# A change to a kernel

A Trainium2 kernel in raw Bass. Each change is traced through the code before it is run; then its result is given, and at the end why.

## The inputs

From the reference program:

~~~python
kernel_name = 'mk_metaformer_d2_conv_nchw1024_r4_6d2b71'
~~~

The reference program's inputs, by name, type and shape:

~~~text
x: float32 [16, 256, 16, 16]
L0_conv_conv_w: float32 [8, 8]
L0_conv_conv_b: float32 [8]
L0_conv_gn_w: float32 [8]
L0_conv_gn_b: float32 [8]
L0_ffn_gate_w: float32 [8, 256]
L0_ffn_w1: float32 [8, 512, 256]
L0_ffn_w2: float32 [8, 256, 512]
L0_ffn_w3: float32 [8, 512, 256]
L1_conv_weight: float32 [256, 256]
L1_conv_bias: float32 [256, 1]
L1_ffn_gate_w: float32 [256, 8]
L1_ffn_gate_b: float32 [8]
L1_ffn_w1: float32 [8, 256, 1024]
L1_ffn_b1: float32 [8, 1024]
L1_ffn_w2: float32 [8, 1024, 256]
L1_ffn_b2: float32 [8, 256]
~~~

## The kernel

This version passes the check below. Parts that the changes do not touch are left out, as marked.

~~~python
from contextlib import ExitStack
import concourse.bass as bass
from concourse import mybir
ALU = mybir.AluOpType
ACT = mybir.ActivationFunctionType
AX = mybir.AxisListType
F32 = mybir.dt.float32
F16 = mybir.dt.float16
I32 = mybir.dt.int32
U32 = mybir.dt.uint32
P = 128
NB, C, HW = 16, 256, 16
L = HW * HW
KC = C // P
# ... lines 15 to 19 left out
E = 8
FH = (512, 1024)
TILE = 256
TILES = (2 * NB * L + E * TILE) // TILE
# ... lines 24 to 26 left out
def bass_metaformer(nc, x, conv_w, conv_b, gn_w, gn_b, gate0, w1, w2, w3, weight, bias,
                    gate1, gate1_b, v1, b1, v2, b2, out):
    ctx = ExitStack()
    with ctx:
        def sb(name, shape, dt=F32):
            return ctx.enter_context(nc.sbuf_tensor(name, shape, dt))
        def sem(name):
            return ctx.enter_context(nc.semaphore(name))
        def sem2(name):
            return [sem(f"{name}_{j}") for j in range(2)]
# ... lines 37 to 40 left out
        zb = bank[2:6]
        yb = bank[6]
        misc = bank[7]
        tok = sb("tok", [P, NT, C])
        region = sb("region", [P, 8192])
        wreg = sb("wreg", [P, 32768])
        line = region[:, 0:2048].rearrange("p (r k b l) -> p r k b l", r=2, k=KC, b=NB)
        sig = region[:, 2048:4096].rearrange("p (r k b l) -> p r k b l", r=2, k=KC, b=NB)
        rows = region[:, :].bitcast(F16).rearrange("p (t c) -> p t c", t=NT)
# ... lines 50 to 59 stand in the diff
        x_in = wreg[:, 16384:24576].rearrange("p (b k n) -> p b k n", b=NB, k=KC)
        w1_s = wreg[:, 0:8192].bitcast(F16).rearrange("p (e k s n) -> p e k s n", e=E, k=KC, s=2)
# ... lines 62 to 68 stand in the diff
        sig_mix = region[:, 6144:7168].rearrange("p (j k n) -> p j k n", j=2, k=KC)
        own = iter((region[:, a:b] for a, b in [(7168 + 64 * n, 7232 + 64 * n) for n in range(7)]))
        four = lambda v: v.rearrange("p (r k b) -> p r k b", r=2, k=KC)
        coef, a_gn, b_gn, soft, shift = (four(next(own)) for _ in range(5))
        ends = next(own)[:, 0:KC * NB].rearrange("p (k b) -> p k b", k=KC)
        soft_in = next(own)
        soft_t = region[0:64, 7616:7872].rearrange("p (a n) -> p a n", a=2)
        soft_s = region[0:64, 7872:7904].rearrange("p (a n) -> p a n", a=2)
        in_group = region[:, 7904:8032]
        conv_bd = region[:, 8032:8160]
# ... lines 79 to 83 left out
        small8 = region[0:CG, 8176:8176 + CG + 3]
        repeat8 = region[0:CG, 5120:5120 + P]
        small = region[:, 8160:8160 + CG + 5]
# ... lines 87 to 92 left out
            "p (j r s k n) -> p j r s k n", j=2, r=2, s=2, k=KC)
        conv1_nat = xn[:, 0].rearrange("p a c -> p (a c)").rearrange("p (q i) -> p q i", q=KC)
        gate0_nat = xt[0:E, 1].rearrange("p k n -> p (k n)")[:, 0:C]
        b1_nat = xt[0:64, 1].rearrange("p k n -> p (k n)")[:, C:C + P]
        gath0 = [[xn[:, 0], xn[:, 1], xt[:, 0], xt[:, 1]],
                 [wreg[:, 14336 + 512 * n:14848 + 512 * n].rearrange("p (a c) -> p a c", a=2) for n in range(4)]]
        gath1 = [wreg[:, 512 * n:512 * n + 512].rearrange("p (a c) -> p a c", a=2) for n in range(4)]
        quart = [v[:, j, h] for v in (xn, xt) for j in range(2) for h in range(2)]
# ... lines 101 to 106 stand in the diff
        lane_f, group_f = (by_choice(xn_all[:, 512 + 64 * q:576 + 64 * q]) for q in range(2))
        id_f = by_choice(xt_all[:, 960:1024])
        hot_group = xt_all[:, 0:8 * GROUPS].bitcast(F16).rearrange("p (b v n) -> p b v n", v=2, n=GROUPS)
        hot_one = xt_all[:, 8 * GROUPS:12 * GROUPS].bitcast(F16).rearrange("p (b n) -> p b n", n=GROUPS)
        pad_f, sum_f, to_f = (xn_all[:, 704 + GROUPS * q:704 + GROUPS * (q + 1)] for q in range(3))
        conv1_wt = sb("conv1_wt", [P, KC, C])
        gate_w = sb("gate_w", [P, 2, KC, E])
        gate_b = sb("gate_b", [P, E])
# ... lines 115 to 128 left out
        b1_t = sb("b1_t", [P, E, 8])
        peak = sb("peak", [P, E, 3])
# ... lines 131 to 139 left out
        step = sem("vector_step")
        consts = sem("consts")
        params = sem("params")
        x_loaded = [sem(f"x_loaded_{q}") for q in range(4)]
        x_turned, x_copied = sem2("x_turned"), sem2("x_copied")
        stats = sem("stats")
        var_ready, sd_ready = sem("var_ready"), sem("sd_ready")
        norm_order = {0: 1, 4: 2, 1: 3, 2: 4, 3: 5}
        xn_ready, xn_turned, xt_ready, xt_used = sem2("xn_ready"), sem2("xn_turned"), sem2("xt_ready"), sem2("xt_used")
        bd_ready, lines_ready, gates_psum, sig_ready = sem("bd_ready"), sem("lines_ready"), sem("gates_psum"), sem("sig_ready")
        signed, pool_mid, gated_by_pool = sem("signed"), sem("pool_mid"), sem("gated_by_pool")
        gated_mid, gn_stats = sem("gated_mid"), sem("gn_stats")
        logit_ready, logit_turned, logit_sub, logit_exp = sem("logit_ready"), sem("logit_turned"), sem("logit_sub"), sem("logit_exp")
        soft_ready, soft_turned, shift_ready, shift_psum = sem("soft_ready"), sem("soft_turned"), sem("shift_ready"), sem("shift_psum")
        mix_ready, mix_psum, mix_sig, mix_out = sem2("mix_ready"), sem2("mix_psum"), sem2("mix_sig"), sem2("mix_out")
        mix_turned, mix_added = sem2("mix_turned"), sem2("mix_added")
        fin_turned, fin_copied, fin_stored = sem2("fin_turned"), sem2("fin_copied"), sem2("fin_stored")
        def pairs(eng, body, first=0):
            body(first)
# ... lines 159 to 165 stand in the diff
            gates = sig[:, r, k, :, 0:HW].unsqueeze(3).to_broadcast([P, NB, HW, HW])
            return eng.tensor_tensor(image_rows(gated[:, r, k, :]), image_rows(g[:, k, :]), gates, ALU.mult)
        def gate_by_columns(eng, r, k):
            gates = sig[:, r, k, :, HW:2 * HW].unsqueeze(2).to_broadcast([P, NB, HW, HW])
            o = image_rows(gated[:, r, k, :])
            return eng.tensor_tensor(o, o, gates, ALU.mult)
        def free(eng, semaphore, count):
            if not isinstance(count, int) or count > 0:
                eng.wait_ge(semaphore, count)
        scratch = wreg[:, 32256:32768]
        nat_loaded, nat_turned, nat_copied, bias_loaded = sem("nat_loaded"), sem("nat_turned"), sem("nat_copied"), sem("bias_loaded")
        small_psum, small_ready = sem("small_psum"), sem("small_ready")
        gates_loaded = sem("gates_loaded")
        two = lambda name: [sem(f"{name}{f}") for f in range(2)]
        rows_hi, rows_ready = sem2("rows_hi"), sem2("rows_ready")
        logits_kept, exp_in, exp_out = sem2("logits_kept"), two("exp_in"), two("exp_out")
        hots_ready, counts_psum, moves_ready, rows_stored = two("hots_ready"), two("counts_psum"), two("moves_ready"), two("rows_stored")
        listed, list_taken = sem("listed"), sem("list_taken")
        fetches_copied, puts_copied = two("fetches_copied"), two("puts_copied")
        ids_listed = sem("ids_listed")
        y_used = [sem(f"y_used_{n}") for n in range(4)]
        y_gathered = [[sem(f"y_gathered_{n}") for n in range(4)], x_loaded]
# ... lines 188 to 194 stand in the diff
        v1_scaled, v1_lo, fac_ready = sem("v1_scaled"), sem("v1_lo"), two("fac_ready")
        xr_loaded, xc_ready = ([two(f"{name}{r}_") for r in range(2)] for name in ("xr_loaded", "xc_ready"))
        z_ready, silu_done, hid_ready, hi_ready, lo_ready = two("z_ready"), two("silu_done"), sem("hid_ready"), two("hi_ready"), two("lo_ready")
        y_ready, y_copied, y_free = two("y_ready"), two("y_copied"), two("y_free")
        bias_added, conv_added = sem2("bias_added"), sem2("conv_added")
        block = ctx.enter_context(nc.Block())
        @block.sync
        def _(sp):
            for q in range(4):
                sp.dma_start(x_in[:, 4 * q:4 * q + 4].rearrange("p b k n -> p (b k) n"),
                             x[4 * q:4 * q + 4].rearrange("b (k p) l -> p (b k) l", p=P)).then_inc(x_loaded[q], 16)
            sp.dma_start(conv1_nat, weight.rearrange("(q p) i -> p q i", p=P)).then_inc(nat_loaded, 16)
            sp.dma_start(gate0_nat, gate0).then_inc(nat_loaded, 16)
            sp.dma_start(b1_nat, b1.rearrange("e (c n) -> (e c) n", n=P)).then_inc(nat_loaded, 16)
            sp.dma_start(small8[:, 0:CG], conv_w.rearrange("o i -> i o"), allow_slow_non_contiguous=True).then_inc(params, 16)
            for c, v in enumerate((conv_b, gn_w, gn_b)):
                sp.dma_start(small8[:, CG + c:CG + c + 1], v.rearrange("(c a) -> c a", a=1)).then_inc(params, 16)
            sp.dma_start(gate_w[:, 1], gate1.rearrange("(k p) e -> p k e", p=P)).then_inc(gates_loaded, 16)
            def load_stage0(e, j, loaded):
                for m, w in enumerate((w1, w3)):
                    sp.dma_start(stage0[:, j, m].rearrange("p (c d) -> p c d", c=4),
                                 w[bass.ds(e, 1)].rearrange("a (c p) d -> p (a c) d", p=P)).then_inc(loaded[j], 16)
                sp.dma_start(stage0[:, j, 2].rearrange("p (c h) -> p c h", c=KC),
                             w2[bass.ds(e, 1)].rearrange("a (c p) h -> p (a c) h", p=P)).then_inc(loaded[j], 16)
            def load_stage1(e, j):
                sp.dma_start(stage1[:, j, 0].rearrange("p (c h) -> p c h", c=KC),
                             v1[bass.ds(e, 1)].rearrange("a (c p) h -> p (a c) h", p=P)).then_inc(stage_loaded[1][j], 16)
                sp.dma_start(stage1[:, j, 1].rearrange("p (c d) -> p c d", c=8),
                             v2[bass.ds(e, 1)].rearrange("a (c p) d -> p (a c) d", p=P)).then_inc(stage_loaded[1][j], 16)
            def store_rows(f, i):
                for j in range(2):
                    sp.wait_ge(rows_ready[j], HB * f + i + 1)
                sp.dma_start(rows_x[f][bass.ds(i * 4 * P, 4 * P)].rearrange("(t p) c -> p t c", p=P),
                             rows[:, bass.ds(4 * i, 4), :]).then_inc(rows_stored[f], 16)
            def load_outputs(f, i, side=0):
                by_token = rows_y[f][0:2 * NT * P].rearrange("(k t p) c -> p k t c", k=2, p=P)
                for q in range(4):
                    free(sp, y_used[q], HB * f + i - (1 - f))
                    sp.dma_start((gath0[side], gath1)[f][q],
                                 by_token[:, :, bass.ds(4 * i + q, 1), :].rearrange("p k t c -> p (k t) c")
# ... lines 235 to 237 left out
            with sp.Fori(0, HB // 2 - 1) as h:
                for j in range(2):
                    store_rows(0, 2 * h + j)
                    sp.wait_ge(peak_ready, 2 * h + j + 1)
                    load_stage0(2 * h + j + 2, j, scan0_loaded)
            for j in range(2):
                store_rows(0, HB - 2 + j)
                sp.wait_ge(peak_ready, E - 1 + j)
                load_stage0(j, j, stage_loaded[0])
            with sp.Fori(1, E // 2) as i:
                for j in range(2):
                    sp.wait_ge(w_turned, 6 * (2 * i + j - 1))
                    load_stage0(2 * i + j, j, stage_loaded[0])
            def turn_rows(f, n):
                for r in range(2):
# ... lines 253 to 272 stand in the diff
                    sp.wait_ge(by, e - 1)
                load_stage1(e, e % 2)
            for side in range(2):
                load_outputs(0, side, side)
            for h in range(1, 3):
                for side in range(2):
                    load_outputs(0, 2 * h + side, side)
                load_stage1(h + 1, (h + 1) % 2)
            load_outputs(0, HB - 2)
# ... lines 282 to 285 left out
            with sp.Fori(0, HB) as i:
                store_rows(1, i)
            total = turn_tiles(1)
            for r in range(2):
                sp.wait_ge(xc_ready[r][1], 16 * total + 32)
            sp.wait_ge(y_free[1], 32 * total + 16)
            pairs(sp, lambda i: load_outputs(1, i))
        CONSTS = 17
        @block.gpsimd
        def _(pool):
# ... lines 296 to 339 left out
            def after(n, waits):
                with pool.Fori(n, n + 1) as m:
                    waits(m)
            def spread_peaks(f):
                nc.gpsimd.partition_all_reduce(peak_all[:].rearrange("p e m -> p (e m)"), peak[:].rearrange("p e m -> p (e m)"),
                                               P, bass.bass_isa.ReduceOp.max).then_inc(peak_spread[f], 1)
            def feed_experts(f):
# ... lines 347 to 351 left out
                total = pool.value_load(bounds[0:1, E:E + 1], min_val=E, max_val=TILES)
# ... lines 353 to 355 left out
                pool.dma_start(to, bias_of.partition_broadcast(P)).then_inc(y_free[f], 16)
                def put(n):
                    pool.wait_ge(y_free[f], 32 * n + 16)
                    nc.gpsimd.tensor_copy(put_now[:], moves[:, bass.ds(2 * n, 2), 1]).then_inc(puts_copied[f], 1)
# ... lines 360 to 363 left out
                    for g_ in range(2):
                        nc.gpsimd.indirect_dma_start(rows_y[f], bass.IndirectOffsetOnAxis(ap=put_now[:, g_:g_ + 1], axis=0),
                                                     y_rows[:, g_, :], None).then_inc(y_free[f], 16)
                def fetch_next(n):
                    if not isinstance(n, int):
                        for r in range(2):
                            pool.wait_ge(xr_loaded[r][f], 16 * n + 16)
                    nc.gpsimd.tensor_copy(fetch_now[:], moves[:, bass.ds(2 * n, 2), 0]).then_inc(fetches_copied[f], 1)
                    after(n, lambda m: pool.wait_ge(fetches_copied[f], m + 1))
                    for r in range(2):
                        after(n, lambda m: pool.wait_ge(xc_ready[r][f], 16 * m + 16))
                        fetch(f, r, fetch_now[:, r:r + 1])
                fetch_next(0)
                with pool.Fori(0, total) as n:
                    fetch_next(n + 1)
                    put(n)
                def all_done(m):
                    for r in range(2):
                        pool.wait_ge(xr_loaded[r][f], 16 * m + 48)
# ... lines 383 to 389 stand in the diff
                nc.gpsimd.tensor_tensor(v1_s[:, e, :, 1, :], stage1_of(e)[:, 0].rearrange("p (c n) -> p c n", c=KC),
                                        v1_s[:, e, :, 0, :], ALU.subtract).then_inc(v1_lo, 1)
            def add_bias(i):
                for j in range(2):
                    pool.wait_ge(xn_ready[j], HB * 2 + i + 1)
                    t = tok[:, bass.ds(4 * i + 2 * j, UT), :]
                    nc.gpsimd.tensor_tensor(t, t, bias_rows[:].unsqueeze(1).to_broadcast([P, UT, C]), ALU.add
                                            ).then_inc(bias_added[j], 1)
            for f in range(2):
                feed_experts(f)
                if f == 0:
# ... lines 401 to 403 left out
                    for e in range(E // 2, E):
                        with pool.Fori(2 * e - E, 2 * e - E + 2) as i:
# ... lines 406 to 412 left out
        def _(pe):
            def norm_turn(s, i, j):
                pe.wait_ge(xn_ready[j], HB * s + i + 1)
                free(pe, xt_ready[j], HB * s + i)
                to = turn[j][:].rearrange("p (k n) -> p k n", k=KC)
                for k in range(KC):
                    for h in range(UT):
                        last = pe.transpose(to[:, k, h * P:(h + 1) * P], xn[:, j, h, k * P:(k + 1) * P], ident[:])
                last.then_inc(xn_turned[j], 1)
            def turn_images(i):
                for j in range(2):
                    pe.wait_ge(x_loaded[i // 2], 16)
                    free(pe, x_copied[j], i)
                    to = turn[j][:].rearrange("p (h c) -> p h c", h=UT)
                    for h in range(UT):
                        for k in range(KC):
                            last = pe.transpose(to[:, h, k * P:(k + 1) * P], x_in[:, 2 * i + j, k, h * P:(h + 1) * P], ident[:])
                    last.then_inc(x_turned[j], 1)
# ... lines 431 to 459 left out
            def mix_sums(i, j):
                pe.wait_ge(mix_ready[j], i + 1)
                free(pe, mix_sig[j], i)
                for k in range(KC):
                    for r in range(2):
                        u = 2 * i + j
                        last = pe.matmul(zb[j][:, k * L:(k + 1) * L], mix[:, j, r, k], gated[:, r, k, u * L:(u + 1) * L],
                                         start=(r == 0), stop=(r == 1))
                last.then_inc(mix_psum[j], 1)
            def turn_gated(i, j):
                pe.wait_ge(mix_out[j], i + 1)
                free(pe, mix_added[j], i)
                to = turn[j][:].rearrange("p (h c) -> p h c", h=UT)
                for h in range(UT):
                    for k in range(KC):
                        last = pe.transpose(to[:, h, k * P:(k + 1) * P], sig_mix[:, j, k, h * P:(h + 1) * P], ident[:])
                last.then_inc(mix_turned[j], 1)
# ... lines 477 to 483 left out
            def router(f, i, j):
                pe.wait_ge(xt_ready[j], HB * (2 * f + 1) + i + 1)
                free(pe, logits_kept[j], HB * f + i)
                for h in range(UT):
                    for k in range(KC):
                        last = pe.matmul(zb[j][:, h * E:(h + 1) * E], xt[:, j, k, h * P:(h + 1) * P],
                                         gate_w[:, f, k], start=(k == 0), stop=(k == KC - 1))
                last.then_inc(xt_used[j], 1)
            def routing(f):
# ... lines 493 to 510 left out
                with pe.Fori(1, HB - 1) as i:
                    lists(i)
                lists(HB - 1, stop=True)
            def stage_turns(i, j):
                e = 2 * i + j
                pe.wait_ge(stage_loaded[0][j], 48 * (i + 1))
                bank_free = lambda q: free(pe, w_lo[0], 6 * e + q - 5)
                for m in range(2):
                    for k in range(KC):
                        bank_free(2 * m + k)
                        for c in range(4):
                            last = pe.transpose(zb[2 * m + k][:, c * P:(c + 1) * P],
                                                stage0[:, j, m, c * C + k * P:c * C + (k + 1) * P], ident[:])
                        last.then_inc(w_turned, 1)
                for c in range(4):
                    if c % 2 == 0:
                        bank_free(4 + c // 2)
                    for k in range(KC):
                        last = pe.transpose(turn[c // 2][:, (c % 2) * C + k * P:(c % 2) * C + (k + 1) * P],
                                            stage0[:, j, 2, k * FH[0] + c * P:k * FH[0] + (c + 1) * P], ident[:])
                    if c % 2:
                        last.then_inc(w_turned, 1)
            PARTS = ((0, 0), (0, 1), (1, 0))
            def up(f, e, h, b):
                ws = (w1_s, w3_s) if f == 0 else (v1_s,)
                for c in (2 * h, 2 * h + 1):
                    for m, w in enumerate(ws):
                        z, at = (zb[c], m) if f == 0 else (zb[h], c % 2)
                        to = z[:, at * TILE:(at + 1) * TILE]
                        for k in range(KC):
                            for ws_, xs_ in PARTS:
                                last = pe.matmul(to, w[:, e, k, ws_, c * P:(c + 1) * P], x_cols[:, bass.ds(b, 1), :, xs_, k, :].rearrange("p j r n -> p (j r) n"),
                                                 start=(k == 0 and ws_ + xs_ == 0), stop=(k == KC - 1 and ws_ == 1))
                    if f == 0 or c % 2:
                        last.then_inc(z_ready[f], 1)
            def down(f, e, tile, h, halves):
                w = (w2_s, v2_s)[f]
                for c in (2 * h, 2 * h + 1):
                    if f == 0:
                        pe.wait_ge(hi_ready[0], 2 * halves * tile + c + 1)
                    elif c == 2 * h:
                        pe.wait_ge(lo_ready[1], halves * tile + h + 1)
                    for hs in range(2):
# ... lines 554 to 556 left out
                        for r, ws_ in ((0, 0), (0, 1), (1, 0), (1, 1)) if hs == 0 else ((0, 0), (1, 0)):
                            first = c == 0 and r == 0 and hs + ws_ == 0
                            end = c == 2 * halves - 1 and hs == 1
                            last = pe.matmul(yb[:, r * C:(r + 1) * C], lhs[:, c, r * P:(r + 1) * P], w[:, e, c, ws_, :],
                                             start=first, stop=end, skip_group_check=True)
                if h == halves - 1:
                    last.then_inc(y_ready[f], 1)
            def experts(f):
# ... lines 565 to 569 left out
                edges = [pe.value_load(bounds[0:1, e:e + 1], min_val=0, max_val=TILES) for e in range(E + 1)]
                for e in range(E):
                    with pe.Fori(edges[e], edges[e + 1]) as n:
                        for r in range(2):
                            pe.wait_ge(xc_ready[r][f], 16 * n + 16)
# ... lines 575 to 581 left out
            with pe.Fori(1, E // 2) as i:
# ... lines 583 to 585 left out
            def mix_channels(i, j):
                pe.wait_ge(xt_ready[j], HB * 2 + i + 1)
                free(pe, conv_added[j], i)
                for h in range(UT):
                    for k in range(KC):
                        last = pe.matmul(zb[j][:, h * C:(h + 1) * C], xt[:, j, k, h * P:(h + 1) * P], conv1_wt[:, k],
                                         start=(k == 0), stop=(k == KC - 1))
                last.then_inc(xt_used[j], 1)
# ... lines 594 to 600 left out
            with pe.Fori(1, HB - 1) as i:
# ... lines 602 to 607 left out
            def turn_result(i):
                for j in range(2):
                    for h in range(UT):
                        pe.wait_ge(y_used[2 * j + h], HB + i + 1)
                    free(pe, fin_copied[j], i)
                    to = turn[j][:].rearrange("p (k n) -> p k n", k=KC)
                    for k in range(KC):
                        for h in range(UT):
                            last = pe.transpose(to[:, k, h * P:(h + 1) * P], xn[:, j, h, k * P:(k + 1) * P], ident[:])
                    last.then_inc(fin_turned[j], 1)
            pairs(pe, turn_result)
        @block.scalar
        def _(act):
# ... lines 621 to 624 left out
            def copy_images(i):
                for j in range(2):
                    act.wait_ge(x_turned[j], i + 1)
                    act.activation(tok[:, bass.ds(4 * i + 2 * j, UT), :].rearrange("p h c -> p (h c)"),
# ... lines 629 to 633 left out
            act.activation(b1_t[:].rearrange("p e c -> p (e c)"), zb[1][:, 64:128], ACT.Copy).then_inc(nat_copied, 1)
# ... lines 635 to 637 left out
            with act.Fori(0, HB) as i:
                for j in range(2):
                    act.wait_ge(xn_turned[j], i + 1)
                    act.activation(g[:, :, bass.ds((2 * i + j) * L, L)], turn[j][:].rearrange("p (k n) -> p k n", k=KC),
# ... lines 642 to 651 left out
            def mix_gates(i):
                for j in range(2):
                    act.wait_ge(mix_psum[j], i + 1)
                    free(act, mix_turned[j], i)
                    for k in range(KC):
                        last = act.activation(sig_mix[:, j, k], zb[j][:, k * L:(k + 1) * L], ACT.Sigmoid,
                                              bias=shift[:, 1, k, bass.ds(2 * i + j, 1)])
                    last.then_inc(mix_sig[j], 1)
            pairs(act, mix_gates)
            def to_columns(s, i, j):
                act.wait_ge(xn_turned[j], HB * s + i + 1)
                free(act, xt_used[j], HB * (s - 1) + i)
                act.activation(xt[:, j].rearrange("p k n -> p (k n)"), turn[j][:], ACT.Copy).then_inc(xt_ready[j], 1)
            def route(f):
                deviation(2 * f + 1)
                def units(i):
                    for j in range(2):
                        act.wait_ge(xn_ready[j], HB * (2 * f + 1) + i + 1)
                        act.activation(rows[:, bass.ds(4 * i + 2 * j, UT), 0:C], xn[:, j], ACT.Copy, scale=XSCALE
                                       ).then_inc(rows_hi[j], 1)
                        to_columns(2 * f + 1, i, j)
                pairs(act, units)
                act.wait_ge(exp_in[f], 1)
                act.activation(ex, logits, ACT.Exp).then_inc(exp_out[f], 1)
                with act.Fori(0, HB) as i:
                    for b in range(8):
                        act.wait_ge(listed, 8 * HB * f + 8 * i + b + 1)
                        if b % 2 == 0:
# ... lines 680 to 696 stand in the diff
                    with act.Fori(edges[e], edges[e + 1]) as n:
                        for h in range(halves):
                            if f == 0:
                                for c in (2 * h, 2 * h + 1):
                                    act.wait_ge(z_ready[0], 2 * halves * n + c + 1)
                                    act.activation(gate_act[:, h, (c % 2) * TILE:(c % 2 + 1) * TILE], zb[c][:, 0:TILE], ACT.Silu,
                                                   scale=fac[:, 0, e:e + 1]).then_inc(silu_done[f], 1)
                                for c in (2 * h, 2 * h + 1):
                                    act.wait_ge(hid_ready, 2 * halves * n + c + 1)
                                    act.activation(hid_hi[:, c], hid[:, h, (c % 2) * TILE:(c % 2 + 1) * TILE], ACT.Copy
                                                   ).then_inc(hi_ready[f], 1)
                            else:
                                act.wait_ge(z_ready[1], halves * n + h + 1)
                                for c in range(2):
                                    last = act.activation(gate_act[:, h, c * TILE:(c + 1) * TILE], zb[h][:, c * TILE:(c + 1) * TILE],
                                                          ACT.Silu, bias=b1_t[:, e, 2 * h + c:2 * h + c + 1], scale=fac[:, 0, e:e + 1])
                                last.then_inc(silu_done[f], 1)
                        if f == 0:
                            act.wait_ge(y_ready[f], n + 1)
# ... lines 716 to 724 stand in the diff
                for j in range(2):
                    e = 2 * i + j
                    for q in range(6):
                        act.wait_ge(w_turned, 6 * e + q + 1)
                        m, k = divmod(q, 2)
                        to = ((w1_s, w3_s)[m][:, bass.ds(e, 1), k, 0, :].rearrange("p a n -> p (a n)") if m < 2 else
                              w2_s[:, bass.ds(e, 1), 2 * k:2 * k + 2, 0, :].rearrange("p a c n -> p (a c) n"))
                        src = zb[q][:] if m < 2 else turn[k][:].rearrange("p (c n) -> p c n", c=2)
                        act.activation(to, src, ACT.Copy, scale=scl[:, bass.ds(e, 1), m:m + 1].rearrange("p a b -> p (a b)")
                                       ).then_inc(w_hi[0], 1)
# ... lines 735 to 741 stand in the diff
                               scale=scl[:, e, m:m + 1]).then_inc(w_hi[1], 1)
            def scale_v1(e):
                stage = stage1_of(e)[:, 0]
                act.activation(stage, stage, ACT.Copy, scale=scl[:, e, 0:1]).then_inc(v1_scaled, 1)
            for e in range(E // 2):
                high1(e, 0)
                high1(e, 1)
                scale_v1(e)
            deviation(2)
            for i in range(HB):
                e = E // 2 + i // 2
                for j in range(2):
# ... lines 754 to 756 left out
                    elif j == 0:
# ... lines 758 to 762 left out
            def store_result(i):
                for j in range(2):
                    act.wait_ge(fin_turned[j], i + 1)
                    free(act, fin_stored[j], 16 * i)
                    act.activation(xt[:, j].rearrange("p k n -> p (k n)"), turn[j][:], ACT.Copy).then_inc(fin_copied[j], 1)
                for j in range(2):
                    act.wait_ge(fin_copied[j], i + 1)
                    act.dma_start(out[bass.ds(2 * i + j, 1)].rearrange("a (k p) l -> p (a k) l", p=P), xt[:, j]
# ... lines 771 to 775 left out
        def _(dve):
            done = [0]
            def chain(ins):
                done[0] += 1
                ins.then_inc(step, 1)
                dve.wait_ge(step, done[0])
# ... lines 782 to 797 left out
            def tile_stats(s, i, j):
                for h in range(UT):
                    t = 4 * i + 2 * j + h
                    dve.bn_stats(st[:, bass.ds(t, 1), :].rearrange("p a b -> p (a b)"),
                                 tok[:, bass.ds(t, 1), :].rearrange("p a b -> p (a b)")).then_inc(stats, 1)
            def norm(s, i, j):
                if s % 2:
                    free(dve, rows_ready[j], HB * (s // 2) + i)
                free(dve, xn_turned[j], HB * s + i)
                for h in range(UT):
                    t = 4 * i + 2 * j + h
                    last = dve.tensor_scalar(xn[:, j, h], tok[:, bass.ds(t, 1), :].rearrange("p a b -> p (a b)"),
                                             mean[:, bass.ds(t, 1)], rstd[:, bass.ds(t, 1)], ALU.subtract, ALU.mult)
                last.then_inc(xn_ready[j], 1)
            with dve.Fori(0, HB) as i:
# ... lines 813 to 827 left out
            for r, op in enumerate((ALU.add, ALU.max)):
                for k in range(KC):
                    v = g[:, k, :].rearrange("p (b h w) -> p b h w", b=NB, h=HW)
                    dve.tensor_reduce(line[:, r, k, :, 0:HW], v, AX.X, op).then_inc(lines_ready, 1)
                    dve.tensor_reduce(line[:, r, k, :, HW:2 * HW], v.rearrange("p b h w -> p b w h"), AX.X, op).then_inc(lines_ready, 1)
# ... lines 833 to 840 left out
            def maxima(k):
                return dve.tensor_reduce(ends[:, k], gated[:, 1, k, :].rearrange("p (b n) -> p b n", b=NB), AX.X, ALU.max)
# ... lines 843 to 845 left out
            for k in range(KC):
                last = dve.tensor_scalar(sig[:, 1, k, :, 0:HW], sig[:, 1, k, :, 0:HW], sign, None, ALU.mult)
            last.then_inc(signed, 1)
# ... lines 849 to 876 left out
            chain(dve.tensor_reduce(soft_s[:, 0, :], of_group(misc[0:64, 0:P]), AX.X, ALU.max))
# ... lines 878 to 880 left out
            chain(dve.tensor_reduce(soft_s[:, 0, :], of_group(soft_t[:, 1, :]), AX.X, ALU.add))
# ... lines 882 to 892 left out
            def masks(i, j):
                free(dve, mix_psum[j], i)
                for r in range(2):
                    for k in range(KC):
                        last = dve.tensor_scalar(mix[:, j, r, k], in_group[:], coef[:, r, k, bass.ds(2 * i + j, 1)],
                                                 None, ALU.mult)
                last.then_inc(mix_ready[j], 1)
            masks(0, 0)
            masks(0, 1)
            def gate_units(i, more):
                for j in range(2):
                    dve.wait_ge(mix_sig[j], i + 1)
                    dve.tensor_tensor(sig_mix[:, j], sig_mix[:, j], g[:, :, bass.ds((2 * i + j) * L, L)],
                                      ALU.mult).then_inc(mix_out[j], 1)
                    if more:
                        masks(i + 1, j)
                for j in range(2):
                    dve.wait_ge(mix_turned[j], i + 1)
                    t = tok[:, bass.ds(4 * i + 2 * j, UT), :].rearrange("p h c -> p (h c)")
# ... lines 912 to 915 left out
            with dve.Fori(0, HB - 1) as i:
# ... lines 917 to 919 left out
            def scan0_peaks(e, j):
                dve.wait_ge(scan0_loaded[j], 24 * (e - j) + 48)
                dve.tensor_reduce(peak[:, bass.ds(e, 1), :].rearrange("p a m -> p (a m)"), stage0[:, j], AX.X, ALU.max,
                                  apply_absolute_value=True).then_inc(peak_ready, 1)
            def route(f):
                s = 2 * f + 1
                deviations(s, C, 1e-5)
                def keep_logits(i):
                    for j in range(2):
                        dve.wait_ge(xt_used[j], HB * (s - 1) + i + 1)
                        dve.tensor_copy(logits[:, bass.ds(4 * i + 2 * j, UT), :],
                                        zb[j][:, 0:UT * E].rearrange("p (t e) -> p t e", e=E)).then_inc(logits_kept[j], 1)
                def units(i, i_odd, before=None):
# ... lines 933 to 938 left out
                    for j in range(2):
                        dve.wait_ge(rows_hi[j], HB * f + i + 1)
                        at = rows[:, bass.ds(4 * i + 2 * j, UT), :]
# ... lines 942 to 945 left out
                with dve.Fori(1, HB // 2) as h:
# ... lines 947 to 955 left out
                if f == 1:
                    dve.wait_ge(y_free[0], 16)
                    chain(dve.tensor_tensor(lg, logits, over_t(gate_b[:]), ALU.add))
                chain(dve.tensor_reduce(red[:, 0, :], lg, AX.X, ALU.max))
                dve.tensor_tensor(lg, lg, over_e(red[:, 0, :]), ALU.subtract).then_inc(exp_in[f], 1)
                dve.wait_ge(exp_out[f], 1)
                chain(dve.tensor_reduce(red[:, 0, :], ex, AX.X, ALU.add))
                chain(dve.reciprocal(red[:, 1, :], red[:, 0, :]))
                chain(dve.tensor_tensor(ex, ex, over_e(red[:, 1, :]), ALU.mult))
                for k, hot in enumerate((hot1, hot2)):
                    chain(dve.tensor_reduce(top[:, k, :], ex, AX.X, ALU.max))
                    chain(dve.tensor_tensor(eq, ex, over_e(top[:, k, :]), ALU.is_equal))
                    chain(dve.tensor_tensor(eq, eq, over_t(rank[:]), ALU.mult))
                    chain(dve.tensor_reduce(red[:, 0, :], eq, AX.X, ALU.max))
# ... lines 970 to 985 left out
                for e in range(E):
                    last = dve.tensor_tensor_scan(incl[:, :, e], eq[:, :, e], tot[:, :, e], 0.0, ALU.mult, ALU.add)
                chain(last)
# ... lines 989 to 1002 left out
                for k, hot in enumerate((hot1, hot2)):
                    chain(dve.tensor_tensor(eq, slot_f, hot, ALU.mult))
                    chain(dve.tensor_reduce(red[:, k, :], eq, AX.X, ALU.add))
# ... lines 1006 to 1013 left out
                def lists(i):
                    for b in range(8):
                        q, k = divmod(b, 2)
                        at = lambda v: v[:, k, bass.ds(4 * i + q, 1)]
                        if f or not isinstance(i, int):
# ... lines 1019 to 1034 left out
                chain(dve.tensor_copy(moves[:, 0:GROUPS, 1], to_f))
                chain(dve.tensor_scalar(moves[:, 0:GROUPS - 2, 0], moves[:, 2:GROUPS, 1], NT * P - 1, None, ALU.bitwise_and))
                chain(dve.memset(moves[:, GROUPS - 2:GROUPS + 2, 0], 0))
                dve.tensor_scalar(first_rows[:], moves[:, 0:2, 1], NT * P - 1, None, ALU.bitwise_and).then_inc(moves_ready[f], 1)
            def scales(f):
                at = lambda v: v.rearrange("p e m -> p (e m)")
                dve.wait_ge(peak_spread[f], 1)
                chain(dve.tensor_scalar(at(pw).bitcast(U32), at(peak_all).bitcast(U32), 0x7F800000, None, ALU.bitwise_and))
                chain(dve.tensor_scalar(at(pw), at(pw), 2.0 ** -40, None, ALU.max))
# ... lines 1044 to 1055 stand in the diff
                    dve.wait_ge(w_hi[0], 6 * e + q + 1)
                    if m < 2:
                        to, hi = ((w1_s, w3_s)[m][:, bass.ds(e, 1), k, s_, :].rearrange("p a n -> p (a n)") for s_ in (1, 0))
                        src = zb[q][:]
                    else:
                        to, hi = (w2_s[:, bass.ds(e, 1), 2 * k:2 * k + 2, s_, :].rearrange("p a c n -> p (a c) n") for s_ in (1, 0))
                        src = turn[k][:].rearrange("p (c n) -> p c n", c=2)
                    dve.scalar_tensor_tensor(to, src, scl[:, bass.ds(e, 1), m:m + 1].rearrange("p a b -> p (a b)"),
                                             hi, ALU.mult, ALU.subtract).then_inc(w_lo[0], 1)
# ... lines 1065 to 1069 left out
            def factors(f):
                p = [pw[:, :, m] for m in range(3)]
                if f == 0:
# ... lines 1073 to 1075 left out
                    last = dve.tensor_tensor(fac[:, 2], per_e[:, 0], p[2], ALU.mult)
                else:
# ... lines 1078 to 1081 left out
                    last = dve.scalar_tensor_tensor(fac[:, 2], per_e[:, 0], 2.0 ** -19, p[1], ALU.mult, ALU.mult)
                last.then_inc(fac_ready[f], 1)
                dve.wait_ge(fac_ready[f], 1)
            def experts(f):
                halves = FH[f] // (2 * P)
                edges = [dve.value_load(bounds[0:1, e:e + 1], min_val=0, max_val=TILES) for e in range(E + 1)]
                for e in range(E):
                    with dve.Fori(edges[e], edges[e + 1]) as n:
                        for h in range(halves):
# ... lines 1091 to 1093 left out
                            if f == 0:
                                half = lambda v, c: v[:, (c % 2) * TILE:(c % 2 + 1) * TILE]
                                for c in (2 * h, 2 * h + 1):
                                    dve.wait_ge(silu_done[f], 2 * halves * n + c + 1)
                                    dve.scalar_tensor_tensor(half(hid[:, h], c), zb[c][:, TILE:2 * TILE], fac[:, 1, e:e + 1],
                                                             half(gate_act[:, h], c), ALU.mult, ALU.mult).then_inc(hid_ready, 1)
                                for c in (2 * h, 2 * h + 1):
                                    dve.wait_ge(hi_ready[f], 2 * halves * n + c + 1)
                                    dve.tensor_tensor(hid_lo[:, c], half(hid[:, h], c), hid_hi[:, c], ALU.subtract
                                                      ).then_inc(lo_ready[f], 1)
                            else:
                                dve.tensor_scalar(to_hi, gate_act[:, h], fac[:, 1, e:e + 1], None, ALU.mult
                                                  ).then_inc(hi_ready[f], 1)
                                dve.wait_ge(hi_ready[f], halves * n + h + 1)
                                dve.scalar_tensor_tensor(to_lo, gate_act[:, h], fac[:, 1, e:e + 1], to_hi, ALU.mult, ALU.subtract
                                                         ).then_inc(lo_ready[f], 1)
                        if f == 1:
                            dve.wait_ge(y_ready[f], n + 1)
                            dve.wait_ge(y_free[f], 32 * n + 16)
# ... lines 1113 to 1120 stand in the diff
                w = lambda t, k: top[:, 2 + k, bass.ds(t, 1)]
                for q in (2 * j, 2 * j + 1):
                    t = 4 * i + q
                    dve.wait_ge(y_gathered[side][q], 8 * (i - side) + 16 + 16 * side if f == 0 else 8 * HB + 16 * (i + 1))
                    dve.scalar_tensor_tensor(row(t), y(q)[:, 0], w(t, 0), row(t), ALU.mult, ALU.add).then_inc(y_half[f], 1)
                for h in range(UT):
                    q = 2 * j + h
                    t = 4 * i + q
                    dve.wait_ge(y_half[f], t + 1)
                    dve.scalar_tensor_tensor(row(t) if to is None else to[:, h], y(q)[:, 1], w(t, 1), row(t),
# ... lines 1131 to 1133 left out
            with dve.Fori(0, E // 2) as i:
# ... lines 1135 to 1140 left out
            def combine_tiles(i, side):
                for j in range(2):
                    combine(0, i, j, None, side)
                for q in range(4):
                    dve.wait_ge(y_used[q], i + 1)
                    t = 4 * i + q
                    dve.bn_stats(st[:, bass.ds(t, 1), :].rearrange("p a b -> p (a b)"),
                                 tok[:, bass.ds(t, 1), :].rearrange("p a b -> p (a b)")).then_inc(stats, 1)
# ... lines 1149 to 1155 left out
            def add_mixed(i):
                for j in range(2):
                    dve.wait_ge(xt_used[j], HB + i + 1)
                    dve.wait_ge(bias_added[j], i + 1)
                    t = tok[:, bass.ds(4 * i + 2 * j, UT), :].rearrange("p h c -> p (h c)")
# ... lines 1161 to 1166 left out
            for e in range(E // 2, E):
                with dve.Fori(2 * e - E, min(2 * e - E + 2, HB - 1)) as i:
# ... lines 1169 to 1177 left out
            def final_units(i):
                for j in range(2):
                    free(dve, fin_turned[j], i)
# ... lines 1181 to 1203 left out
~~~

## The check

Each version is built for the chip and then run in the instruction-level simulator with its race detector on. The run must end, and the outputs must be finite and agree with the reference within bounds. A version can fail by a data race, a semaphore race, a deadlock, NaN or inf, wrong values, a read of memory that it has not written, or a refusal by the build. The simulator fills memory that was never written with NaN and refuses most reads of bytes that still belong to an earlier tile.

## Change 1, to the kernel above

~~~diff
--- before.py
+++ after.py
@@ -50,10 +50,10 @@
         gate_act = region[:, 0:2048].rearrange("p (h n) -> p h n", h=4)
         hid_hi = region[:, 2048:3072].bitcast(F16).rearrange("p (c n) -> p c n", n=TILE)
         hid_lo = region[:, 3072:4096].bitcast(F16).rearrange("p (c n) -> p c n", n=TILE)
-        hid = region[:, 5632:6656].rearrange("p (h n) -> p h n", h=2)
+        hid = region[:, 5120:6144].rearrange("p (h n) -> p h n", h=2)
         b2_all = region[:, 5632:7680].rearrange("p (e c) -> p e c", e=E)
         x_rows = region[:, 4096:4608].bitcast(F16).rearrange("p (g c) -> p g c", g=2)
-        y_rows = region[:, 5120:5632].rearrange("p (g c) -> p g c", g=2)
+        y_rows = region[:, 4608:5120].rearrange("p (g c) -> p g c", g=2)
         stage1 = region[:, :].rearrange("p (j m n) -> p j m n", j=2, m=2)
         g = wreg[:, 0:8192].rearrange("p (k n) -> p k n", k=KC)
         gated = wreg[:, 8192:24576].rearrange("p (r k n) -> p r k n", r=2, k=KC)
@@ -62,7 +62,9 @@
         w3_s = wreg[:, 8192:16384].bitcast(F16).rearrange("p (e k s n) -> p e k s n", e=E, k=KC, s=2)
         w2_s = wreg[:, 16384:24576].bitcast(F16).rearrange("p (e c s n) -> p e c s n", e=E, c=4, s=2)
         stage0 = wreg[:, 24576:30720].rearrange("p (j m n) -> p j m n", j=2, m=3)
-        scan1 = wreg[:, 24576:32768].rearrange("p (j m n) -> p j m n", j=2, m=2)
+        ahead1 = wreg[:, 24576:32768].rearrange("p (j m n) -> p j m n", j=2, m=2)
+        piece1 = region[:, 6144:8192].rearrange("p (j m n) -> p j m n", j=2, m=2)
+        PIECES = 32
         v1_s = wreg[:, 0:16384].bitcast(F16).rearrange("p (e k s n) -> p e k s n", e=E, k=KC, s=2)
         v2_s = wreg[:, 16384:32768].bitcast(F16).rearrange("p (e c s n) -> p e c s n", e=E, c=8, s=2)
         mix = region[:, 5120:6144].rearrange("p (j r k n) -> p j r k n", j=2, r=2, k=KC)
@@ -101,6 +103,7 @@
         ex, hot1, hot2, eq, slot_f, incl, tot = (q.rearrange("p (t e) -> p t e", e=E) for q in quart[1:])
         hots16 = quart[0][:, 0:NT * E // 2].bitcast(F16).rearrange("p (t e) -> p t e", e=E)
         xn_all, xt_all = (v.rearrange("p j a c -> p (j a c)") for v in (xn[:], xt[:]))
+        peak_piece = xn_all[:, 0:2 * PIECES].rearrange("p (m q) -> p m q", m=2)
         hot_lane = xn_all[:, 0:8 * P // 2].bitcast(F16).rearrange("p (b n) -> p b n", n=P)
         by_choice = lambda v: v.rearrange("p (k t) -> p k t", k=2)
         slot_i, lane_i, group_i = (by_choice(xn_all[:, 512 + 64 * q:576 + 64 * q].bitcast(U32)) for q in range(3))
@@ -159,7 +162,7 @@
             with eng.Fori(first + 1, HB) as i:
                 body(i)
         def stage1_of(e):
-            return scan1[:, 1 - e] if e < 2 else stage1[:, e % 2]
+            return ahead1[:, e] if e < 2 else stage1[:, e % 2]
         def image_rows(v):
             return v.rearrange("p (b h w) -> p b h w", b=NB, h=HW)
         def gate_by_rows(eng, r, k):
@@ -188,7 +191,7 @@
         y_half = two("y_half")
         peak_ready, peak_spread = sem("peak_ready"), two("peak_spread")
         scan0_loaded = sem2("scan0_loaded")
-        scan_loaded, scanned = sem2("scan_loaded"), sem("scanned")
+        piece_loaded, scanned, peaks_found, ahead_loaded = sem("piece_loaded"), sem("scanned"), sem("peaks_found"), sem("ahead_loaded")
         stage_loaded = [sem2(f"stage_loaded{f}") for f in range(2)]
         w_scale, w_turned, w_hi, w_lo = two("w_scale"), sem("w_turned"), two("w_hi"), two("w_lo")
         before_again = sem("before_again")
@@ -253,20 +256,36 @@
                     sp.wait_ge(xr_loaded[r][f], 16 * (n + 1))
                     to = x_cols[:, bass.ds(n % 2, 1), r].rearrange("p j s k n -> p (j s k) n")
                     sp.dma_start_transpose(to, x_rows[:, r]).then_inc(xc_ready[r][f], 16)
+            blocks = (v1.rearrange("e i (h f) -> (e i h) f", f=512), v2.rearrange("e (i t) d -> (e i) (t d)", t=2))
+            def load_piece(n):
+                for m in range(2):
+                    row = n * P if isinstance(n, int) else (n % PIECES) * P
+                    slot = n if isinstance(n, int) else n % 2
+                    sp.dma_start(piece1[:, bass.ds(slot, 1), m, :].rearrange("p j n -> p (j n)"),
+                                 blocks[m][bass.ds(row, P), :]).then_inc(piece_loaded, 16)
             def turn_tiles(f):
                 sp.wait_ge(moves_ready[f], 1)
                 edges = [sp.value_load(bounds[0:1, e:e + 1], min_val=0, max_val=TILES) for e in range(E + 1)]
                 turn_rows(f, 0)
                 turn_rows(f, 1)
+                if f == 0:
+                    load_piece(0)
                 for e in range(E):
                     with sp.Fori(edges[e], edges[e + 1]) as n:
                         sp.wait_ge(z_ready[f], 4 * n + 4)
                         turn_rows(f, n + 2)
+                        if f == 0:
+                            with sp.Fori(n, n + 1) as m:
+                                sp.wait_ge(piece_loaded, 32 * m + 32)
+                            with sp.Fori(n, n + 1) as m:
+                                sp.wait_ge(scanned, m)
+                            load_piece(n + 1)
                 return edges[E]
             total = turn_tiles(0)
-            for r in range(2):
-                sp.wait_ge(xc_ready[r][0], 16 * total + 32)
-            sp.wait_ge(y_free[0], 32 * total + 16)
+            sp.wait_ge(peaks_found, 1)
+            for waited, each, more in ((piece_loaded, 32, 32), (xc_ready[0][0], 16, 32), (xc_ready[1][0], 16, 32), (y_free[0], 32, 16)):
+                with sp.Fori(total, total + 1) as m:
+                    sp.wait_ge(waited, each * m + more)
             sp.dma_start(bias_rows[:], bias.rearrange("c a -> (c a)").partition_broadcast(P)).then_inc(bias_loaded, 16)
             def reload_stage1(e):
                 for by in (w_lo[1], v1_lo):
@@ -383,7 +402,7 @@
                     pool.wait_ge(y_free[f], 32 * m + 48)
                 after(total - 1, all_done)
                 if f == 0:
-                    pool.wait_ge(scanned, E)
+                    pool.wait_ge(peaks_found, 1)
                     spread_peaks(1)
             def split_v1(e):
                 pool.wait_ge(v1_scaled, e + 1)
@@ -680,17 +699,17 @@
                             act.activation(hot_group[:, b, 0], hot_one[:, b], ACT.Copy, scale=lane[:, 0:1])
                         act.activation(hot_group[:, b, 1], hot_one[:, b], ACT.Copy,
                                        scale=id_f[:, b % 2, bass.ds(4 * i + b // 2, 1)]).then_inc(ids_listed, 1)
-            def load_scan(n):
-                e = E - 1 - n
-                act.dma_start(scan1[:, n % 2, 0].rearrange("p (c h) -> p c h", c=KC),
-                             v1[e].rearrange("(c p) h -> p c h", p=P)).then_inc(scan_loaded[n % 2], 16)
-                act.dma_start(scan1[:, n % 2, 1].rearrange("p (c d) -> p c d", c=8),
-                             v2[e].rearrange("(c p) d -> p c d", p=P)).then_inc(scan_loaded[n % 2], 16)
+            def load_ahead(e):
+                act.dma_start(ahead1[:, e, 0].rearrange("p (c h) -> p c h", c=KC),
+                              v1[e].rearrange("(c p) h -> p c h", p=P)).then_inc(ahead_loaded, 16)
+                act.dma_start(ahead1[:, e, 1].rearrange("p (c d) -> p c d", c=8),
+                              v2[e].rearrange("(c p) d -> p c d", p=P)).then_inc(ahead_loaded, 16)
             def experts(f):
                 halves = FH[f] // (2 * P)
                 if f == 0:
                     act.wait_ge(w_lo[0], 6 * E)
-                    load_scan(0)
+                    for e in range(2):
+                        load_ahead(e)
                 edges = [act.value_load(bounds[0:1, e:e + 1], min_val=0, max_val=TILES) for e in range(E + 1)]
                 act.wait_ge(fac_ready[f], 1)
                 for e in range(E):
@@ -716,9 +735,6 @@
                             act.wait_ge(y_free[f], 32 * n + 16)
                             act.activation(y_rows.rearrange("p g c -> p (g c)"), yb[:], ACT.Copy, scale=fac[:, 2, e:e + 1]
                                            ).then_inc(y_copied[f], 1)
-                    if f == 0 and e < E - 1:
-                        free(act, scanned, e)
-                        load_scan(e + 1)
             route(0)
             act.wait_ge(w_scale[0], 1)
             with act.Fori(0, E // 2) as i:
@@ -735,7 +751,9 @@
             experts(0)
             act.wait_ge(w_scale[1], 1)
             def high1(e, m):
-                if m == 0 and e >= 2:
+                if m == 0 and e < 2:
+                    act.wait_ge(ahead_loaded, 64)
+                elif m == 0:
                     act.wait_ge(stage_loaded[1][e % 2], 32 * (e // 2))
                 w, c = ((v1_s, KC), (v2_s, 8))[m]
                 act.activation(w[:, e, :, 0, :], stage1_of(e)[:, m].rearrange("p (c n) -> p c n", c=c), ACT.Copy,
@@ -1044,12 +1062,19 @@
                 chain(dve.reciprocal(at(inv), at(pw)))
                 dve.tensor_scalar(at(scl), at(inv), BIG, None, ALU.mult).then_inc(w_scale[f], 1)
                 dve.wait_ge(w_scale[f], 1)
-            def scan1_peaks(e):
-                dve.wait_ge(scan_loaded[e % 2], 32 * (e // 2 + 1))
-                last = dve.tensor_reduce(peak[:, E - 1 - e, 0:2], scan1[:, e % 2], AX.X, ALU.max, apply_absolute_value=True)
-                if e == E - 1:
-                    last = dve.tensor_reduce(peak[:, :, 2], b1_t[:], AX.X, ALU.max, apply_absolute_value=True)
-                last.then_inc(scanned, 1)
+            def scan1_peaks(n):
+                with dve.Fori(n, n + 1) as m:
+                    dve.wait_ge(piece_loaded, 32 * m + 32)
+                dve.tensor_reduce(peak_piece[:, :, bass.ds(n % PIECES, 1)].rearrange("p m a -> p (m a)"),
+                                  piece1[:, bass.ds(n % 2, 1)].rearrange("p j m n -> p (j m) n"), AX.X, ALU.max,
+                                  apply_absolute_value=True).then_inc(scanned, 1)
+            def peaks1(total):
+                dve.tensor_reduce(peak[:, :, 2], b1_t[:], AX.X, ALU.max, apply_absolute_value=True)
+                with dve.Fori(total, total + 1) as m:
+                    dve.wait_ge(scanned, m)
+                chain(dve.tensor_reduce(peak[:, :, 0:2].rearrange("p e m -> p m e"),
+                                        peak_piece[:].rearrange("p m (e q) -> p m e q", e=E), AX.X, ALU.max))
+                dve.sem_inc(peaks_found, 1)
             def lows0(e):
                 for q in range(6):
                     m, k = divmod(q, 2)
@@ -1113,8 +1138,10 @@
                             dve.scalar_tensor_tensor(y_rows, yb[:].rearrange("p (g c) -> p g c", g=2), fac[:, 2, e:e + 1],
                                                      b2_all[:, e].unsqueeze(1).to_broadcast([P, 2, C]), ALU.mult, ALU.add
                                                      ).then_inc(y_copied[f], 1)
-                    if f == 0:
-                        scan1_peaks(e)
+                        if f == 0:
+                            scan1_peaks(n)
+                if f == 0:
+                    peaks1(edges[E])
             def combine(f, i, j, to, side=0):
                 row = lambda t: tok[:, bass.ds(t, 1), :].rearrange("p a c -> p (a c)")
                 y = lambda q: (gath0[side], gath1)[f][q]
~~~

### Trace

1. Hunks in order.
 - Region map: `hid` moves 5632:6656 -> 5120:6144, `y_rows` moves 5120:5632 -> 4608:5120.
 - `scan1` is renamed `ahead1` (same wreg 24576:32768); new `piece1` is region 6144:8192; PIECES = 32.
 - `peak_piece` is xn_all[:, 0:64].
 - `stage1_of(e)` for e < 2 takes slot e, not 1 - e.
 - Semaphores: `scan_loaded` (2) goes; `piece_loaded`, `peaks_found`, `ahead_loaded` come.
 - SP: `blocks`, `load_piece`, extra loads and waits in `turn_tiles(0)`, and one-trip loops round the final waits.
 - Pool: waits `peaks_found` instead of `scanned`.
 - ACT: `load_ahead` for e = 0, 1 replaces `load_scan`; `high1` waits `ahead_loaded` 64.
 - DVE: `scan1_peaks(n)` per tile, `peaks1(total)` after the tiles.

2. Region map in stage 0 experts, in fp32 columns: `gate_act` uses h = 0, 1, so 0:1024; `hid_hi` 2048:3072; `hid_lo` 3072:4096; `x_rows` 4096:4608; `y_rows` 4608:5120; `hid` 5120:6144; `piece1` 6144:8192. These are disjoint, and piece1 is 2*2*512 = 2048 columns, ending exactly at 8192. In stage 1 `b2_all` is 5632:7680; the printed stage 1 branch works from `gate_act`, `to_hi` and `to_lo`, not `hid`, and y_rows ends at 5120. The move closes.

3. Are the pieces the whole of v1 and v2? `"e i (h f) -> (e i h) f"` with f = 512 gives 8*256*2 = 4096 rows; v2 gives 8*512 = 4096 rows of 512. 4096/128 = 32 pieces, four per expert. Piece 0 is expert 0, piece 4 expert 1, piece 31 expert 7. `"p m (e q) -> p m e q", e=E` groups columns 4e..4e+3, which matches.

4. Are all 32 pieces scanned before `peaks1`? Two choices of 4096 tokens are 8192 rows; a tile has 256. The sum of per-expert ceilings is at least 32 and at most TILES = 40. The loop runs n = 0..total-1 with total >= 32, so columns 0..31 are all written. At n = 32 the index wraps to 0 and the same maximum is rewritten. No unwritten column of `peak_piece` is read.

5. Slots and counts, SP against DVE.
 - Before the loop: `load_piece(0)`, slot 0, 32 increments.
 - n = 0: waits piece_loaded 32, scanned 0, then loads piece 1 into slot 1.
 - n = 1: waits 64 and scanned 1 (piece 0 read), then loads piece 2 into slot 0.
 - n = 17: waits 576 and scanned 17 (pieces 0..16), loads piece 18 into slot 0, last used by 16.
 - n = total-1: waits scanned total-1, loads piece `total` into slot total%2, last used by total-2.
 DVE at tile m waits `32 * m + 32`. Could increments of piece m+1 meet that count early? SP issues piece m+1 only after observing 32m+32, so only one piece is in flight, and its two DMAs are awaited as a full sum. This answers the Trainium skill's DMA page warning about DMAs sharing one semaphore. The count closes.

6. Does the new pair of waits make a cycle? SP iteration n first does `turn_rows(f, n + 2)`, which needs pool's `fetch_next(n + 1)`, which comes after `put(n - 1)`, which needs the y of tile n-1. DVE's part of tile n-1 follows scan(n-2), whose piece was issued in SP iteration n-3 (or before the loop). SP then waits scan(n-1), whose piece was issued in iteration n-2. DVE's scan(n) uses the piece of iteration n-1. Every dependence points to an earlier SP iteration. For n = 0, piece 0 is issued before the loop. For the last tile, piece total-1 comes from iteration total-2. No cycle.

7. First write of piece1: `rows` covered all of region and `store_rows(0, ...)` reads it by DMA. Is `load_piece(0)` after those reads? It is issued after `turn_rows(0, 0)`, where SP waits `xr_loaded[r][f], 16 * (n + 1)`. That gather reads rows_x in DRAM by arbitrary row, so it has to follow all stores; its own wait is in left-out lines. Completed gathers then order the piece load behind the stores. `hid` and `y_rows` follow the same chain through z_ready.

8. `peak_piece` shares xn_all with `hot_lane`. The first scan is DVE work at the end of tile 0, after `moves` was built from `to_f`, the result of PE's last lists matmuls; the copy out of PSUM is in left-out lines, but PE's matmuls complete in order, and z_ready of tile 0 also comes later in PE's stream than the lists. So hot_lane has been read. The next foreign writer is `load_outputs(0, 0, 0)` into xn[:, 0], and SP waits `peaks_found` before that. Both ends close.

9. `peaks1`: does its reduce see the last scans? Each scan increments `scanned`, and DVE waits `scanned >= total`; a same-engine read needs such a wait by the Trainium skill's VectorE page. The b1 reduce has no increment, but VectorE is strict FIFO and the next reduce is chained on `step`, awaited before `dve.sem_inc(peaks_found, 1)`. A sequencer increment is no completion signal by itself; here the preceding wait supplies completion. `chain` stays outside register loops, so its static count holds. The printed `peak` is [P, 8, 3]: output [P, 2, 8] with steps 1 and 3, input [P, 2, 8, 4]; shapes agree and both are in SBUF.

10. Older reader of `peak`: pool's spread for f = 0, finished before `dve.wait_ge(peak_spread[f], 1)` in `scales(0)`. Pool's second spread waits `peaks_found`, after both reduces and after scales(0) has read `peak_all`. Closed.

11. Merging in `"p m a -> p (m a)"` has m = 2 with step 32 and a = 1. Is that mergeable? a has one element, so the result is one step-32 dimension; `load_outputs` uses the same form, `(k t)` with t of one. DMA slices are [128, 512], contiguous in each partition; plain loads beside SP's transposes need no serialization.

12. `ahead1`: ACT waits `w_lo[0] >= 6 * E` = 48, so every stage0 block has been turned and both halves of 24576:32768 are free of it. Four DMAs give 64; `high1(0, 0)` and `high1(1, 0)` wait 64. The loads and `stage1_of` both use slot e. `scale_v1`, `split_v1` and the low parts come behind that read. v2_s of experts 4..7 overlays this area, but experts 0 and 1 are finished first through `reload_stage1`'s pattern and the sequence of expert conversions, whose slot reversal is the only layout change.

13. SP's end of stage 0: `peaks_found`, then piece_loaded 32*total+32. Issued pieces number total+1, so the sum is exact and the unused last piece has landed before `load_stage1(3, 1)` writes region 4096:8192. xc_ready and y_free keep their old counts. x_rows is dead by then through xc_ready, y_rows and hid through y_free.

14. Forecast: no fault follows from the printed lines. The riskiest access is the DMA of piece n+1 into the slot DVE read for n-1, closed by `sp.wait_ge(scanned, m)`. The residue is register use of the nested one-trip loops and the unseen lines around rows_stored. The version is expected to pass.

Verdict before the run: it passes the check (chance of passing: 87 in 100).

### Result

The version passed the check. It also gave the right result on a Trainium2 chip.

## Why change 1 passed

A near version failed with a semaphore race:

~~~text
SemaphoreRace: SP (I-946) increments semaphore 209:stage_loaded1_0 from 32 to 48 and is not ordered after Activation (I-6136)'s wait for it >= 32, which can be met by Activation (I-5712) (incremented it to 16), Activation (I-5713) (incremented it to 32) and also by Activation (I-5713) (incremented it to 32) and this update: on hardware the wait may pass after either.
~~~

From that version to this one (the hunks that bear on the fault; 2 others are left out):

~~~diff
--- before.py
+++ after.py
@@ -192,5 +192,5 @@
         peak_ready, peak_spread = sem("peak_ready"), two("peak_spread")
         scan0_loaded = sem2("scan0_loaded")
-        piece_loaded, scanned, peaks_found = sem("piece_loaded"), sem("scanned"), sem("peaks_found")
+        piece_loaded, scanned, peaks_found, ahead_loaded = sem("piece_loaded"), sem("scanned"), sem("peaks_found"), sem("ahead_loaded")
         stage_loaded = [sem2(f"stage_loaded{f}") for f in range(2)]
         w_scale, w_turned, w_hi, w_lo = two("w_scale"), sem("w_turned"), two("w_hi"), two("w_lo")
@@ -702,7 +702,7 @@
             def load_ahead(e):
                 act.dma_start(ahead1[:, e, 0].rearrange("p (c h) -> p c h", c=KC),
-                              v1[e].rearrange("(c p) h -> p c h", p=P)).then_inc(stage_loaded[1][e], 16)
+                              v1[e].rearrange("(c p) h -> p c h", p=P)).then_inc(ahead_loaded, 16)
                 act.dma_start(ahead1[:, e, 1].rearrange("p (c d) -> p c d", c=8),
-                              v2[e].rearrange("(c p) d -> p c d", p=P)).then_inc(stage_loaded[1][e], 16)
+                              v2[e].rearrange("(c p) d -> p c d", p=P)).then_inc(ahead_loaded, 16)
             def experts(f):
                 halves = FH[f] // (2 * P)
@@ -752,6 +752,8 @@
             act.wait_ge(w_scale[1], 1)
             def high1(e, m):
-                if m == 0:
-                    act.wait_ge(stage_loaded[1][e % 2], 32 * (e // 2 + 1))
+                if m == 0 and e < 2:
+                    act.wait_ge(ahead_loaded, 64)
+                elif m == 0:
+                    act.wait_ge(stage_loaded[1][e % 2], 32 * (e // 2))
                 w, c = ((v1_s, KC), (v2_s, 8))[m]
                 act.activation(w[:, e, :, 0, :], stage1_of(e)[:, m].rearrange("p (c n) -> p c n", c=c), ACT.Copy,
~~~

The easiest place to break is the completion count for the first two stage 1 experts. ACT loads them, while SP loads experts 2 to 7. In the near version `load_ahead` also incremented `stage_loaded[1][e]`. Its two DMAs took slot 0 to 32, the value for which `high1(0, 0)` waits. SP's `load_stage1(2, 0)` then adds 16 to the same semaphore, and nothing orders it after that wait or after the two increments that the wait counts. The message names this: SP I-946 goes from 32 to 48 against Activation I-6136's wait, beside I-5712 and I-5713. That rule comes from the message. The Trainium skill's DMA page gives the hazard: partial increments of two DMAs in flight can fill one count before the first has landed.

The passing version gives the ahead loads `ahead_loaded`. Four DMAs add 64 in all, `act.wait_ge(ahead_loaded, 64)` needs every one, and no later increment exists. `stage_loaded[1]` now counts SP alone, so `32 * (e // 2)` asks for 32, 64 and 96 on each slot. SP's loads for expert 4 and later follow `w_lo[1]` and `v1_lo` at `e - 1`. Those counts imply that ACT passed the previous wait on that slot.

The trace in hindsight. The forecast was right. Step 12 comes nearest to the deciding point: four DMAs give 64, and both early experts wait for 64. It did not ask whether SP's reloads share that semaphore, and it never recounted `32 * (e // 2)`, so the near version's risk was closed only in passing. Step 5's piece counts and step 6's dependence order hold on recount. Step 7 rests on left-out lines around `rows_stored`, and step 8 on the left-out copy out of PSUM. Step 12's order for `v2_s` of experts 4 to 7 is asserted, with no count traced. The pass settles step 14's doubt about nested one-trip loops for the build and simulator, and the chip run gave the right result.

To carry over. When a change moves the first loads of a buffer sequence to another queue, check whether their completion semaphore is also incremented by the later loads. If it is separated, recount every remaining wait from zero.
